# A change to a kernel

A Trainium2 kernel in raw Bass. Each change is traced through the code before it is run; then its result is given, and at the end why.

## The inputs

The reference program's inputs, by name, type and shape:

~~~text
x: float32 [32, 512, 512]
ctx_1024: float32 [32, 512, 512]
itok_SxS2_0_2016: int32 [512, 512]
L0_xattn_igate_w: float32 [8, 1536]
L0_xattn_igate_b: float32 [8]
L0_xattn_fgate_w: float32 [8, 1536]
L0_xattn_fgate_b: float32 [8]
L0_xattn_rpe: float32 [2017, 512]
L0_xattn_ln_w: float32 [512]
L0_xattn_ln_b: float32 [512]
L0_ffn_base_w: float32 [512, 512]
L0_ffn_base_b: float32 [512]
L0_ffn_gate_w: float32 [10, 512]
L0_ffn_lora_A: float32 [8, 16, 512]
L0_ffn_lora_B: float32 [8, 512, 16]
~~~

## The kernel

This version passes the check below. Parts that the changes do not touch are left out, as marked.

~~~python
from contextlib import ExitStack
import concourse.bass as bass
from concourse import mybir
P = 128
F32 = mybir.dt.float32
I32 = mybir.dt.int32
U32 = mybir.dt.uint32
ALU = mybir.AluOpType
ACT = mybir.ActivationFunctionType
AX_X = mybir.AxisListType.X
BANK = 512
LN_EPS = 1e-5
# ... lines 13 to 17 left out
        self.sem, self.steps = sem, list(steps)
# ... lines 19 to 23 left out
    def step(self, name):
        assert self.steps[self.at % self.n] == name, (name, self.steps[self.at % self.n])
        self.at += 1
        return 1
    def done(self, rnd, name, back=0):
        return rnd * self.n + ((self.BEFORE - back) * self.n + self.number[name])
class Round:
    def __init__(self, k, c):
        self.b, self.par, self.half = k * 2 + c, c % 2, k + c // 2
def build(nc, x, ctxt, hops, igate_w, igate_b, fgate_w, fgate_b, rpe, ln_w, ln_b,
          base_w, base_b, gate_w, lora_A, lora_B, out):
    B, S, DIM = x.shape
    NH = igate_w.shape[0]
    DH = DIM // NH
    KT = DIM // P
    ST = S // P
    E_ALL = gate_w.shape[0]
    E, RANK = lora_A.shape[0], lora_A.shape[1]
# ... lines 42 to 44 left out
    VG = P // B
    SEG_GROUPS = P // VG
    GROUPS = S // VG
    FG = 32
    GR = FG + NH
    Q_OFF = {3: 0, 0: 512, 2: 640, 1: 1024}
    K_OFF = {0: 0, 1: 512, 3: 896, 2: 1024}
    K_BANKS = [[0], [1, 3], [2]]
    CAUSAL = P * ST * (ST + 1) // 2
    with ExitStack() as ctx:
# ... lines 55 to 64 left out
        def bank(n, width=BANK):
            return psum[:, n * BANK:n * BANK + width]
        ident = place(P)
        base_wT = place(KT * DIM).rearrange("p (k o) -> p k o", k=KT)
        route_wT = place(KT * (ER + E_ALL)).rearrange("p (k o) -> p k o", k=KT)
        lora_bT = place(DIM)
# ... lines 71 to 108 left out
        a_all = place(NH * S).rearrange("p (h s) -> p h s", h=NH)
        hop_in = [place(CAUSAL) for _ in range(2)]
        scores = [place(CAUSAL) for _ in range(2)]
        decay = [place(CAUSAL) for _ in range(2)]
# ... lines 113 to 116 left out
        att_c = place(DIM).rearrange("p (h d) -> p h d", h=NH)
        att_sq = place(DIM).rearrange("p (h d) -> p h d", h=NH)
        x1 = [place(DIM) for _ in range(2)]
        x1_b = [place(DIM) for _ in range(2)]
        ffn_x = place(DIM)
        ffn_xT = place(DIM).rearrange("p (k s) -> p k s", k=KT)
        mixT = place(P)
        mix = place(P)
# ... lines 125 to 127 left out
        statT = [place(ST * GR).rearrange("p (t g) -> p t g", t=ST) for _ in range(2)]
# ... lines 129 to 131 left out
        head_rs = place(NH)
# ... lines 133 to 148 left out
        dve_q = Stage(sem("dve_q"), ["stats", "mean", "norm"])
        pe_q = Stage(sem("pe_q"), ["turn"])
        act_q = Stage(sem("act_q"), ["ln", "rstd", "lo", "hi"])
        gathered = [[sem(f"gathered{s}_{v}") for v in range(VG)] for s in range(ST)]
        def hop_order(nmt):
            tiles = [("turn", v, t) for v in range(VG) for t in range(nmt)]
            order = tiles[:2 * nmt]
            for v in range(VG):
                order.append(("prod", v))
                if v + 2 < VG:
                    order += tiles[(v + 2) * nmt:(v + 3) * nmt]
            return order
        def evacuated_by(nmt, step, part):
            return step[0] == "prod" or (step[1] * nmt + step[2]) % 2 == part
        pe_h, dve_h, act_h, pool_h = [], [], [], []
        for s in range(ST):
            order = hop_order(s + 1)
            pe_h.append(Stage(sem(f"pe_h{s}"), order))
            dve_h.append(Stage(sem(f"dve_h{s}"), [o for o in order if evacuated_by(s + 1, o, 0)]))
            act_h.append(Stage(sem(f"act_h{s}"), [o for o in order if evacuated_by(s + 1, o, 1)]))
            pool_h.append(Stage(sem(f"pool_h{s}"), ["index"]))
        xq_loaded = [sem(f"xq_loaded{i}") for i in range(2)]
        ctx_loaded = [sem(f"ctx_loaded{i}") for i in range(2)]
        a_stored = sem("a_stored")
        a_loaded = [sem(f"a_loaded{h}") for h in range(NH)]
        tiles = range(ST)
        heads = range(NH)
        pairs = range(NH // 2)
        dve_p = Stage(sem("dve_p"), [(n, t) for t in tiles for n in ("stats", "mean", "norm")]
                      + ["z", "abs", "min", "logf", "cum", "a", "cmax", "neg", "maxlog"])
        pe_p = Stage(sem("pe_p"), [("x", t) for t in tiles] + [("c", t) for t in tiles] + ["gates", "stats"])
        act_p = Stage(sem("act_p"), [("ln", 0), ("rstd", 0)]
                      + [s for t in range(1, ST) for s in (("x", t - 1), ("ln", t), ("rstd", t))] + [("x", ST - 1)]
# ... lines 182 to 187 stand in the diff
                dve_a_steps += [("add", h), ("mul", h)]
# ... lines 189 to 201 stand in the diff
            if h in (4, 6):
                pe_a_steps.append(("back", (h - 4) // 2))
                dve_a_steps.append(("att", (h - 4) // 2))
            if h == NH:
                pe_a_steps += [("pv", 3), ("back", 3)]
                act_a_steps.append(("att", 3))
                dve_a_steps.append(("att", 3))
        dve_a = Stage(sem("dve_a"), dve_a_steps)
        pe_a = Stage(sem("pe_a"), pe_a_steps)
        act_a = Stage(sem("act_a"), act_a_steps)
        pool_a = Stage(sem("pool_a"), [("mask", h) for h in heads])
        LAYER = [0, 1, 3, 5]
        NORM = [1, 2, 4, 6]
        ROUTE = [2, 3, 5, 7]
        BASE = [3, 4, 6, 8]
        xr_loaded = [sem(f"xr_loaded{i}") for i in range(2)]
        out_stored = [sem(f"out_stored{i}") for i in range(2)]
        dve_f_steps, act_f_steps, pe_f_steps, pool_f_steps = [], [], [], []
        for h in range(NH + 1):
            for t in tiles:
                if ROUTE[t] == h:
                    dve_f_steps.append(("norm", t))
            for t in tiles:
                if LAYER[t] == h:
                    dve_f_steps += [(n, t) for n in ("sum", "mu")]
                    act_f_steps.append(("square", t))
                    pool_f_steps += [(n, t) for n in ("x_b", "center", "scale", "weight")]
            for t in tiles:
# ... lines 230 to 242 stand in the diff
            for t in r_now:
                dve_f_steps += [(n, t) for n in ("max", "shift", "rsum", "prob", "top", "where", "which", "first",
                                                 "both", "pick", "guard", "rpick", "weight", "mix")]
                act_f_steps.append(("xT", t))
                pe_f_steps += [("turn", t), ("route", t)]
            for t in tiles:
                if NORM[t] == h:
                    act_f_steps += [("ln", t), ("rstd", t)]
            act_f_steps += [("exp", t) for t in r_now]
        dve_f = Stage(sem("dve_f"), dve_f_steps)
        act_f = Stage(sem("act_f"), act_f_steps)
        pe_f = Stage(sem("pe_f"), pe_f_steps)
        pool_f = Stage(sem("pool_f"), pool_f_steps)
        passed_total = dict.fromkeys(passed, 0)
        repeats = [1]
        def stand_alone(engine, name):
            engine.sem_inc(passed[name], 1)
            passed_total[name] += repeats[0]
# ... lines 261 to 271 left out
        for t in range(ST):
            jobs.append(([hops_f[:, u, t * P:(t + 1) * P] for u in range(ST)], P, P,
                         hopsT[:, t, :].bitcast(I32), 1.0, False))
        for k in range(KT):
            jobs.append(([base_raw[:, t, k * P:(k + 1) * P] for t in range(KT)], P, P, base_wT[:, k, :], 1.0, False))
        jobs.append(([lora_a_raw[:, k * P:(k + 1) * P] for k in range(KT)], P, ER, route_wT[:, :, 0:ER], 1.0, True))
        jobs.append(([gate_raw[0:E_ALL, k * P:(k + 1) * P] for k in range(KT)], E_ALL, E_ALL,
                     route_wT[:, :, ER:ER + E_ALL], 1.0, True))
        jobs.append(([lora_b_raw[:, t, :, :].rearrange("p e r -> p (e r)") for t in range(KT)], P, P,
# ... lines 281 to 291 left out
        def hops_over(engine):
# ... lines 293 to 295 left out
            engine.wait_ge(dve_q.sem, dve_q.done(GROUPS - 1, "norm"))
            engine.wait_ge(pe_q.sem, pe_q.done(GROUPS - 1, "turn"))
# ... lines 298 to 325 left out
        def hop_copy(engine, copy, stages, s, g, k, par, o, part):
# ... lines 327 to 330 left out
            if o[0] == "turn":
                n = v * nmt + o[2]
                engine.wait_ge(pe_h[s].sem, pe_h[s].done(g, ("prod", (v - 2) % VG), 1 if v < 2 else 0))
                copy(rowsT[v % 2][:, :, o[2] * P:(o[2] + 1) * P],
                     bank(1 + n % 2).rearrange("p (k m) -> p k m", k=KT)).then_inc(stage.sem, stage.step(o))
            else:
# ... lines 337 to 341 left out
                copy(hop_out[par][:, lo:lo + width], bank(3 + 2 * (v % 2) + i, width)).then_inc(
                    stage.sem, stage.step(o))
        @block.sync
        def _(sp):
# ... lines 346 to 371 left out
            def hop_body(s, k, last):
                width = VG * P * (s + 1)
                for par in range(2):
                    g = k * 2 + par
                    if not last:
                        gg = g + SEG_GROUPS * s
                        sp.wait_ge(dve_q.sem, dve_q.done(gg, "norm"))
# ... lines 379 to 386 left out
            def load_xq(r, t):
                sp.wait_ge(dve_p.sem, dve_p.done(r.b, ("norm", (t - 2) % ST), 1 if t < 2 else 0))
                sp.dma_start(xq[t % 2], x_tiles[r.b, t, :, :]).then_inc(xq_loaded[t % 2], 16)
            def load_hop(r, h):
                sp.wait_ge(dve_a.sem, dve_a.done(r.b, ("add", (h - 2) % NH), 1 if h < 2 else 0))
# ... lines 392 to 394 left out
            def load_a(r, h):
                sp.wait_ge(act_a.sem, act_a.done(r.b, ("exp", h), 1))
                if h == 0:
                    sp.wait_ge(a_stored, r.b * 16 + 16)
                sp.dma_start(a_all[:, h, :], a_dram[r.b, h, :].partition_broadcast(P)).then_inc(a_loaded[h], 16)
# ... lines 400 to 430 left out
        def _(pool):
            for s in range(ST):
                pool_h[s].start(pool)
            for st in (pool_p, pool_a, pool_f):
                st.start(pool)
            nc.gpsimd.memset(ident, 0.0).then_inc(pool_setup, 1)
            pool.wait_ge(pool_setup, 1)
            nc.gpsimd.affine_select(out=ident, in_=ident, compare_op=ALU.not_equal, fill=1.0, base=0,
                                    pattern=[[-1, P]], channel_multiplier=1).then_inc(pool_setup, 1)
            nc.gpsimd.memset(head_mask, 1.0).then_inc(pool_setup, 1)
            pool.wait_ge(pool_setup, 3)
            nc.gpsimd.affine_select(out=head_mask[:, 0:1], in_=head_mask[:, 0:1], compare_op=ALU.is_ge, fill=0.0,
                                    base=DH - 1, pattern=[[0, 1]], channel_multiplier=-1)
            nc.gpsimd.affine_select(out=head_mask[:, 1:2], in_=head_mask[:, 1:2], compare_op=ALU.is_ge, fill=0.0,
                                    base=-DH, pattern=[[0, 1]], channel_multiplier=1).then_inc(pool_setup, 1)
            nc.gpsimd.iota(experts.bitcast(I32), pattern=[[1, E_ALL]], base=0,
                           channel_multiplier=0).then_inc(pool_setup, 1)
            pool.wait_ge(pool_setup, 5)
            pool.wait_ge(setup_evac, len(jobs))
            def hop_body(s, k, last):
                nmt = s + 1
                for par in range(2):
# ... lines 453 to 455 left out
                    pool.wait_ge(pe_h[s].sem, pe_h[s].done(g, ("turn", VG - 1, nmt - 1), 2))
                    stand_alone(pool, "pool")
                    nc.gpsimd.tensor_copy(here, groups[:, g + SEG_GROUPS * s, 0:nmt, :]).then_inc(
                        pool_h[s].sem, pool_h[s].step("index"))
                    pool.wait_ge(pool_h[s].sem, pool_h[s].done(g, "index"))
                    for v in range(VG):
                        pool.wait_ge(pe_h[s].sem, pe_h[s].done(g, ("turn", v, nmt - 1), 1))
                        stand_alone(pool, "pool")
                        for t in range(nmt):
                            nc.gpsimd.indirect_dma_start(
                                out=rows[v][:, t, :], out_offset=None, in_=rpe[:, :],
                                in_offset=bass.IndirectOffsetOnAxis(ap=here[:, t, v:v + 1].bitcast(U32), axis=0),
                            ).then_inc(gathered[s][v], 16)
# ... lines 469 to 484 stand in the diff
                            nc.gpsimd.tensor_tensor(x_res[t % 2], x_res[t % 2], ln_b_all, ALU.add).then_inc(
                                pool_f.sem, pool_f.step(("x_b", t)))
                            pool.wait_ge(dve_f.sem, dve_f.done(rf.b, ("mu", t)))
                            pool.wait_ge(dve_f.sem, dve_f.done(rf.b, ("x1", (t - 1) % ST), 1 if t < 1 else 0))
                            nc.gpsimd.tensor_tensor(att_c, att[rf.par][:, t, :, :],
                                                    head_mu.unsqueeze(2).to_broadcast([P, NH, DH]), ALU.add).then_inc(
                                pool_f.sem, pool_f.step(("center", t)))
                            pool.wait_ge(act_f.sem, act_f.done(rf.b, ("head_rs", t)))
                            nc.gpsimd.tensor_tensor(att_c, att_c, head_rs.unsqueeze(2).to_broadcast([P, NH, DH]),
                                                    ALU.mult).then_inc(pool_f.sem, pool_f.step(("scale", t)))
                            pool.wait_ge(pool_f.sem, pool_f.done(rf.b, ("scale", t)))
                            flat = att_c.rearrange("p h d -> p (h d)")
                            nc.gpsimd.tensor_tensor(flat, flat, ln_w1, ALU.mult).then_inc(
                                pool_f.sem, pool_f.step(("weight", t)))
                    for t in tiles:
                        if rf and NORM[t] == h:
                            pool.wait_ge(dve_f.sem, dve_f.done(rf.b, ("x1", t)))
                            pool.wait_ge(dve_f.sem, dve_f.done(rf.b, ("out", (t - 2) % ST), 1 if t < 2 else 0))
                            nc.gpsimd.tensor_tensor(x1_b[t % 2], x1[t % 2], base_b_all, ALU.add).then_inc(
                                pool_f.sem, pool_f.step(("x1_b", t)))
                    for k, at in enumerate((5, 6, 7, 8)):
                        if rp and h == at:
                            pool.wait_ge(pe_a.sem, pe_a.done(rp.b, ("qk", 2 * k + 1), 1))
                            pool.wait_ge(act_p.sem, act_p.done(rp.b, ("x", ST - 1)))
                            stand_alone(pool, "pool")
# ... lines 510 to 516 left out
        def _(act):
            def rstd(stage, rnd, ln, power, dst, variance, scale=1.0):
                nc.scalar.activation(dst, variance, ACT.Ln, bias=eps_col, scale=scale).then_inc(
                    stage.sem, stage.step(ln))
                act.wait_ge(stage.sem, stage.done(rnd, ln))
                nc.scalar.activation(dst, dst, ACT.Exp, scale=-0.5).then_inc(stage.sem, stage.step(power))
# ... lines 523 to 532 left out
            def stats(g):
                act.wait_ge(dve_q.sem, dve_q.done(g, "mean"))
                rstd(act_q, g, "ln", "rstd", x_stats[:, 7:8], x_stats[:, 7:8])
            def turned(par, g):
                act.wait_ge(pe_q.sem, pe_q.done(g, "turn"))
                src = bank(0).rearrange("p (k b) -> p k b", b=B)
                dst = q_diag[par].rearrange("p (k e b) -> p k e b", e=2, b=B)
                for e, name in enumerate(("lo", "hi")):
                    rows_e = slice(e * DH, (e + 1) * DH)
                    nc.scalar.copy(dst[rows_e, :, e, :], src[rows_e]).then_inc(act_q.sem, act_q.step(name))
            act.wait_ge(dve_setup, 4)
            queries(0, 0)
            def hop_body(s, k, last):
                nmt = s + 1
                for par in range(2):
                    g = k * 2 + par
                    for o in hop_order(nmt):
                        ahead = g + (SEG_GROUPS * s + 1)
                        if o == ("prod", 1) and not (last and par):
                            stats(ahead)
# ... lines 553 to 555 left out
                        if evacuated_by(nmt, o, 1):
                            hop_copy(act, nc.scalar.copy, act_h, s, g, k, par, o, 1)
            hop_segments(act, hop_body)
            hops_over(act)
            def run(rp, ra, rf):
                def prepared(t, what):
                    act.wait_ge(pe_p.sem, pe_p.done(rp.b, (what, t)))
                    src = bank(6).rearrange("p (k s) -> p k s", k=KT)
                    if what == "x":
                        if t == 0:
                            act.wait_ge(pool_p.sem, pool_p.done(rp.b, ("pad", KT - 1), 1))
                            act.wait_ge(pe_p.sem, pe_p.done(rp.b, "gates", 1))
                        nc.scalar.copy(qT[:, :, t * P:(t + 1) * P], src).then_inc(act_p.sem, act_p.step(("x", t)))
                    else:
                        if t == 0:
                            act.wait_ge(pe_a.sem, pe_a.done(rp.b, ("qk", NH - 1), 2))
                        nc.scalar.mul(kT[rp.par][:, :, t * P:(t + 1) * P], src, K_SCALE).then_inc(
                            act_p.sem, act_p.step(("c", t)))
                def gates():
                    act.wait_ge(dve_p.sem, dve_p.done(rp.b, "abs"))
                    nc.scalar.activation(g_l[0:NH, :], g_l[0:NH, :], ACT.Exp, scale=-1.0).then_inc(
                        act_p.sem, act_p.step("exp"))
                    act.wait_ge(act_p.sem, act_p.done(rp.b, "exp"))
                    nc.scalar.activation(g_l[0:NH, :], g_l[0:NH, :], ACT.Ln, bias=1.0).then_inc(
                        act_p.sem, act_p.step("ln"))
                def floors():
# ... lines 582 to 614 stand in the diff
                            act.wait_ge(pe_a.sem, pe_a.done(ra.b, ("turn", g, n)))
                            if n == 0:
                                before = (g - 3) // 2 if g >= 3 else NH // 2 - 1
                                act.wait_ge(pe_a.sem, pe_a.done(ra.b, ("pv", before), 1 if g < 3 else 0))
                            lo = K_OFF[group[0]]
                            width = sum(P * (ST - j) for j in group)
# ... lines 621 to 626 stand in the diff
                            rstd(act_f, rf.b, ("head_ln", t), ("head_rs", t), head_rs, head_rs, 1.0 / DH)
                    for t in tiles:
                        if rf and ROUTE[t] == h:
                            act.wait_ge(pe_f.sem, pe_f.done(rf.b, ("turn", t)))
                            act.wait_ge(pe_f.sem, pe_f.done(rf.b, ("base", (t - 1) % ST), 1 if t < 1 else 0))
                            nc.scalar.copy(ffn_xT.rearrange("p k s -> p (k s)"), bank(7)).then_inc(
                                act_f.sem, act_f.step(("xT", t)))
                    if rp and 1 <= h <= ST:
                        prepared(h - 1, "x")
                    if rp and h == 4:
                        prepared(0, "c")
# ... lines 638 to 641 left out
                    if ra:
                        p = {3: 0, 5: 1, 7: 2, 8: 3}.get(h)
                        if p is not None:
                            act.wait_ge(pe_a.sem, pe_a.done(ra.b, ("pv", p)))
                            nc.scalar.copy(attT, bank(5)).then_inc(act_a.sem, act_a.step(("att", p)))
                    for t in tiles:
                        if rf and NORM[t] == h:
                            act.wait_ge(dve_f.sem, dve_f.done(rf.b, ("mean", t)))
                            rstd(act_f, rf.b, ("ln", t), ("rstd", t), f_stats[:, 7:8], f_stats[:, 7:8])
                    if rp and h < ST:
                        act.wait_ge(dve_p.sem, dve_p.done(rp.b, ("mean", h)))
                        st = xq_stats[h % 2]
                        rstd(act_p, rp.b, ("ln", h), ("rstd", h), st[:, 7:8], st[:, 7:8])
                    for t in tiles:
                        if rf and ROUTE[t] == h:
                            act.wait_ge(dve_f.sem, dve_f.done(rf.b, ("shift", t)))
                            nc.scalar.activation(probs, logits, ACT.Exp, accum_out=route[:, 1:2]).then_inc(
                                act_f.sem, act_f.step(("exp", t)))
# ... lines 660 to 663 left out
        def _(dve):
# ... lines 665 to 679 left out
            nc.vector.tensor_tensor(mgate_sum[0:GR, :], mgate_raw[0:GR, DIM:2 * DIM], mgate_raw[0:GR, 2 * DIM:3 * DIM],
                                    ALU.add).then_inc(dve_setup, 1)
            nc.vector.tensor_scalar(ln_w1, ln_w1, 1.0, None, ALU.add).then_inc(dve_setup, 1)
            nc.vector.tensor_copy(experts, experts.bitcast(I32)).then_inc(dve_setup, 1)
            for n, (srcs, rows_in, cols, dst, scale, split) in enumerate(jobs):
# ... lines 685 to 688 left out
                nc.vector.tensor_scalar(dst, src, scale, None, ALU.mult).then_inc(setup_evac, 1)
            dve.wait_ge(setup_evac, len(jobs))
            def query_stats(par, g, half):
                dve.wait_ge(x_group_loaded[par], half * 64 + 64)
                nc.vector.bn_stats(x_stats[:, 0:6], x_group[par]).then_inc(dve_q.sem, dve_q.step("stats"))
                dve.wait_ge(dve_q.sem, dve_q.done(g, "stats"))
                stand_alone(dve, "dve")
                nc.vector.bn_aggr(x_stats[:, 6:8], x_stats[:, 0:6]).then_inc(dve_q.sem, dve_q.step("mean"))
            def query_norm(par, g):
                dve.wait_ge(act_q.sem, act_q.done(g, "rstd"))
                dve.wait_ge(pe_q.sem, pe_q.done(g, "turn", 1))
                nc.vector.tensor_scalar(x_norm, x_group[par], x_stats[:, 6:7], x_stats[:, 7:8], ALU.subtract,
                                        ALU.mult).then_inc(dve_q.sem, dve_q.step("norm"))
# ... lines 702 to 719 left out
            def run(rp, ra, rf):
                def stats_query(t):
                    st = xq_stats[t % 2]
                    dve.wait_ge(xq_loaded[t % 2], rp.b * 32 + 16 * (t // 2 + 1))
                    nc.vector.bn_stats(st[:, 0:6], xq[t % 2]).then_inc(dve_p.sem, dve_p.step(("stats", t)))
                    dve.wait_ge(dve_p.sem, dve_p.done(rp.b, ("stats", t)))
# ... lines 726 to 732 left out
                                            ALU.mult).then_inc(dve_p.sem, dve_p.step(("norm", t)))
# ... lines 734 to 744 left out
                def gates_2():
                    G = bank(6)
                    dve.wait_ge(act_p.sem, act_p.done(rp.b, "ln"))
# ... lines 748 to 751 left out
                    dve.wait_ge(act_p.sem, act_p.done(rp.b, "floor", 1))
                    nc.vector.tensor_tensor_scan(g_c[0:NH, :], one[0:NH, :].to_broadcast([NH, S]), g_m[0:NH, :], 0.0, ALU.mult,
                                                 ALU.add).then_inc(dve_p.sem, dve_p.step("cum"))
# ... lines 755 to 763 left out
                    dve.wait_ge(pe_p.sem, pe_p.done(rp.b, "stats", 1))
                    nc.vector.tensor_scalar(g_rows[0:NH, :], g_z[0:NH, :], -1.0, None, ALU.mult).then_inc(
                        dve_p.sem, dve_p.step("neg"))
                    nc.vector.tensor_tensor(g_c[0:NH, :], g_c[0:NH, :], g_z[0:NH, :], ALU.add).then_inc(
                        dve_p.sem, dve_p.step("maxlog"))
                def head_out(p):
                    dve.wait_ge(pe_a.sem, pe_a.done(ra.b, ("back", p)))
                    dve.wait_ge(dve_a.sem, dve_a.done(ra.b, ("rden", p)))
                    dve.wait_ge(pool_f.sem, pool_f.done(ra.b, ("center", ST - 1), 2))
                    dve.wait_ge(dve_f.sem, dve_f.done(ra.b, ("sum", ST - 1), 2))
                    src = bank(5).rearrange("p (t h d) -> p t h d", t=ST, h=2)
                    nc.vector.tensor_tensor(att[ra.par][:, :, 2 * p:2 * p + 2, :], src,
                                            rden[:, :, 2 * p:2 * p + 2].unsqueeze(3).to_broadcast([P, ST, 2, DH]),
                                            ALU.mult).then_inc(dve_a.sem, dve_a.step(("att", p)))
                for h in range(NH + 1):
                    if ra and h < NH:
# ... lines 780 to 782 left out
                        dve.wait_ge(pe_a.sem, pe_a.done(ra.b, ("turn", (h - 2) % NH, 2), 1 if h < 2 else 0))
                        nc.vector.tensor_tensor(scores[b], psum[:, 0:CAUSAL], hop_in[b], ALU.add).then_inc(
                            dve_a.sem, dve_a.step(("add", h)))
# ... lines 786 to 789 left out
                    for t in tiles:
                        if rf and ROUTE[t] == h:
                            dve.wait_ge(act_f.sem, act_f.done(rf.b, ("rstd", t)))
                            dve.wait_ge(pe_f.sem, pe_f.done(rf.b, ("turn", (t - 1) % ST), 1 if t < 1 else 0))
                            nc.vector.tensor_scalar(ffn_x, x1[t % 2], f_stats[:, 6:7], f_stats[:, 7:8], ALU.subtract,
                                                    ALU.mult).then_inc(dve_f.sem, dve_f.step(("norm", t)))
                    for t in tiles:
                        if rf and LAYER[t] == h:
                            dve.wait_ge(pool_f.sem, pool_f.done(rf.b, ("center", (t - 1) % ST), 1 if t < 1 else 0))
                            dve.wait_ge(dve_a.sem, dve_a.done(rf.b, ("att", 3)))
                            nc.vector.tensor_reduce(head_mu, att[rf.par][:, t, :, :], AX_X, ALU.add).then_inc(
# ... lines 801 to 804 left out
                    if ra and h < NH:
                        dve.wait_ge(pool_a.sem, pool_a.done(ra.b, ("mask", h)))
                        dve.wait_ge(dve_a.sem, dve_a.done(ra.b, ("add", h)))
                        for i in range(ST):
                            part = slice(Q_OFF[i], Q_OFF[i] + P * (i + 1))
                            last = nc.vector.tensor_tensor_reduce(scores[b][:, part], scores[b][:, part],
                                                                  decay[b][:, part], 1.0, 0.0, ALU.mult, ALU.add,
                                                                  row_sum[:, i, h:h + 1])
                        last.then_inc(dve_a.sem, dve_a.step(("mul", h)))
                        if h % 2:
                            p = h // 2
                            two = slice(2 * p, 2 * p + 2)
                            dve.wait_ge(dve_a.sem, dve_a.done(ra.b, ("mul", h)))
                            dve.wait_ge(act_p.sem, act_p.done(ra.b, "stats"))
                            nc.vector.scalar_tensor_tensor(rden[:, :, two], row_sum[:, :, two], -1.0,
                                                           statT[ra.par][:, :, FG + 2 * p:FG + 2 * p + 2],
                                                           ALU.mult, ALU.max).then_inc(
                                dve_a.sem, dve_a.step(("den", p)))
                            dve.wait_ge(dve_a.sem, dve_a.done(ra.b, ("den", p)))
                            nc.vector.tensor_tensor(rden[:, :, two], rden[:, :, two], row_sum[:, :, two],
                                                    ALU.max).then_inc(dve_a.sem, dve_a.step(("abs", p)))
                            dve.wait_ge(dve_a.sem, dve_a.done(ra.b, ("abs", p)))
                            nc.vector.tensor_scalar(rden[:, :, two], rden[:, :, two], NORM_EPS, None,
                                                    ALU.add).then_inc(dve_a.sem, dve_a.step(("eps", p)))
                            dve.wait_ge(dve_a.sem, dve_a.done(ra.b, ("eps", p)))
                            nc.vector.reciprocal(rden[:, :, two], rden[:, :, two]).then_inc(
                                dve_a.sem, dve_a.step(("rden", p)))
                    for t in tiles:
                        if rf and NORM[t] == h:
                            i = t % 2
                            dve.wait_ge(pool_f.sem, pool_f.done(rf.b, ("weight", t)))
                            dve.wait_ge(pool_f.sem, pool_f.done(rf.b, ("x1_b", (t - 2) % ST), 1 if t < 2 else 0))
                            nc.vector.tensor_tensor(x1[i], att_c.rearrange("p h d -> p (h d)"), x_res[i],
                                                    ALU.add).then_inc(dve_f.sem, dve_f.step(("x1", t)))
                            dve.wait_ge(dve_f.sem, dve_f.done(rf.b, ("x1", t)))
                            nc.vector.bn_stats(f_stats[:, 0:6], x1[i]).then_inc(dve_f.sem, dve_f.step(("stats", t)))
                            dve.wait_ge(dve_f.sem, dve_f.done(rf.b, ("stats", t)))
                            stand_alone(dve, "dve")
# ... lines 843 to 854 stand in the diff
                            dve.wait_ge(pool_f.sem, pool_f.done(rf.b, ("x1_b", t)))
                            dve.wait_ge(out_stored[i], rf.b * 32 + 16 * (t // 2) + 32)
                            nc.vector.tensor_tensor(out_tile[i], bank(7), x1_b[i], ALU.add).then_inc(
# ... lines 858 to 863 stand in the diff
                    if ra:
                        for p in {4: [0], 6: [1], 8: [2, 3]}.get(h, []):
                            head_out(p)
                    if rp and h == 5:
                        gates_1()
            def router(rf, t):
                Z = bank(7)[:, 0:ER + E_ALL]
                mx, se, rse, den, dz, rd = (route[:, c:c + 1] for c in range(6))
                top8, where8, which = route[:, 8:16], route[:, 16:24].bitcast(U32), route[:, 24:26]
                picked, mask, weight = route[:, 28:28 + E_ALL], route[:, 40:40 + E_ALL], route[:, 52:52 + E]
                def then(name):
                    dve.wait_ge(dve_f.sem, dve_f.done(rf.b, (name, t)))
                dve.wait_ge(pe_f.sem, pe_f.done(rf.b, ("route", t)))
                nc.vector.tensor_reduce(mx, Z[:, ER:ER + E_ALL], AX_X, ALU.max).then_inc(
# ... lines 878 to 881 left out
                dve.wait_ge(act_f.sem, act_f.done(rf.b, ("exp", t)))
# ... lines 883 to 886 left out
                stand_alone(dve, "dve")
                nc.vector.max(top8, probs).then_inc(dve_f.sem, dve_f.step(("top", t)))
                then("top")
                stand_alone(dve, "dve")
# ... lines 891 to 894 left out
                nc.vector.tensor_scalar(mask, experts, which[:, 0:1], None, ALU.is_equal).then_inc(
                    dve_f.sem, dve_f.step(("first", t)))
                then("first")
                nc.vector.scalar_tensor_tensor(picked, experts, which[:, 1:2], mask, ALU.is_equal, ALU.add).then_inc(
                    dve_f.sem, dve_f.step(("both", t)))
                then("both")
                nc.vector.tensor_tensor_reduce(weight, probs[:, 0:E], picked[:, 0:E], 1.0, 0.0, ALU.mult, ALU.add,
                                               den).then_inc(dve_f.sem, dve_f.step(("pick", t)))
                then("pick")
                nc.vector.scalar_tensor_tensor(dz, den, 0.0, den, ALU.is_le, ALU.add).then_inc(
# ... lines 905 to 911 left out
                dve.wait_ge(pe_f.sem, pe_f.done(rf.b, ("mix", (t - 1) % ST), 1 if t < 1 else 0))
                nc.vector.tensor_tensor(mix.rearrange("p (e r) -> p e r", e=E),
                                        Z[:, 0:ER].rearrange("p (e r) -> p e r", e=E),
                                        weight.unsqueeze(2).to_broadcast([P, E, RANK]), ALU.mult).then_inc(
                    dve_f.sem, dve_f.step(("mix", t)))
# ... lines 917 to 919 left out
        def _(pe):
# ... lines 921 to 935 left out
            def queries(g):
                pe.wait_ge(dve_q.sem, dve_q.done(g, "norm"))
# ... lines 938 to 940 left out
                last.then_inc(pe_q.sem, pe_q.step("turn"))
# ... lines 942 to 980 left out
            def run(rp, ra, rf):
                def prepare(what, t):
                    if what == "x":
                        pe.wait_ge(dve_p.sem, dve_p.done(rp.b, ("norm", t)))
                        before = ("x", t - 1) if t else "stats"
                        pe.wait_ge(act_p.sem, act_p.done(rp.b, before, 0 if t else 1))
                        src = xq_norm
                    else:
                        if t == 0:
                            pe.wait_ge(ctx_loaded[rp.par], rp.half * 16 + 16)
                        pe.wait_ge(act_p.sem, act_p.done(rp.b, ("c", t - 1) if t else ("x", ST - 1)))
# ... lines 992 to 994 left out
                    last.then_inc(pe_p.sem, pe_p.step((what, t)))
                def gates():
                    pe.wait_ge(act_p.sem, act_p.done(rp.b, ("c", ST - 1)))
                    n = 0
                    for w, src in ((gate_qT, qT), (gate_cT, kT[rp.par])):
                        for k in range(KT):
                            last = nc.tensor.matmul(bank(6)[0:GR, :], w[:, k, :], src[:, k, :],
                                                    start=(n == 0), stop=(n == 2 * KT - 1))
                            n += 1
                    last.then_inc(pe_p.sem, pe_p.step("gates"))
                def gate_stats():
                    pe.wait_ge(dve_p.sem, dve_p.done(rp.b, "maxlog"))
                    pe.wait_ge(act_p.sem, act_p.done(rp.b, "floor"))
                    for t in tiles:
                        last = nc.tensor.transpose(bank(6)[:, t * P:(t + 1) * P], g_rows[:, t * P:(t + 1) * P], ident)
                    last.then_inc(pe_p.sem, pe_p.step("stats"))
                def values(p):
                    for h in (2 * p, 2 * p + 1):
                        pe.wait_ge(act_a.sem, act_a.done(ra.b, ("turn", h, 2)))
                    pe.wait_ge(dve_a.sem, dve_a.done(ra.b, ("att", (p - 1) % 4), 1 if p < 1 else 0))
# ... lines 1015 to 1023 left out
                def values_back(p):
                    pe.wait_ge(act_a.sem, act_a.done(ra.b, ("att", p)))
                    for i in range(ST):
                        last = nc.tensor.transpose(bank(5)[:, i * P:(i + 1) * P], attT[:, i * P:(i + 1) * P], ident)
                    last.then_inc(pe_a.sem, pe_a.step(("back", p)))
                for h in range(NH + 1):
                    if ra and h < NH:
                        pe.wait_ge(dve_a.sem, dve_a.done(ra.b, ("add", (h - 1) % NH), 1 if h < 1 else 0))
                        pe.wait_ge(pool_p.sem, pool_p.done(ra.b, ("pad", h // 2)))
                        if h == 0:
                            pe.wait_ge(act_p.sem, act_p.done(ra.b, ("c", ST - 1)))
                        for i in range(ST):
                            last = nc.tensor.matmul(psum[:, Q_OFF[i]:Q_OFF[i] + P * (i + 1)],
                                                    q_padT[:, h // 2, h % 2, i * P:(i + 1) * P],
                                                    kT[ra.par][:, h // 2, 0:P * (i + 1)], start=True, stop=True)
# ... lines 1039 to 1055 stand in the diff
                            pe.wait_ge(dve_a.sem, dve_a.done(ra.b, ("mul", g)))
                            before = 3 * g + n - 2
                            pe.wait_ge(act_a.sem, act_a.done(ra.b, ("turn", before // 3 % NH, before % 3),
                                                             1 if before < 0 else 0))
                            at = 0
                            for j in group:
                                for i in range(j, ST):
                                    last = nc.tensor.transpose(
                                        bank(3 + (3 * g + n) % 2)[:, at:at + P],
                                        scores[g % 2][:, Q_OFF[i] + P * j:Q_OFF[i] + P * (j + 1)], ident)
# ... lines 1066 to 1078 stand in the diff
                        prepare("c", 0)
                        prepare("c", 1)
                    if rp and h == 5:
# ... lines 1082 to 1087 stand in the diff
                        if h in (4, 6):
                            values_back((h - 4) // 2)
                    if ra and h == NH:
                        values(3)
                        values_back(3)
                    for t in tiles:
                        if rf and ROUTE[t] == h:
                            pe.wait_ge(act_f.sem, act_f.done(rf.b, ("xT", t)))
                            pe.wait_ge(dve_f.sem, dve_f.done(rf.b, ("mix", (t - 1) % ST), 1 if t < 1 else 0))
                            for k in range(KT):
                                last = nc.tensor.matmul(bank(7)[:, 0:ER + E_ALL], ffn_xT[:, k, :],
                                                        route_wT[:, k, :], start=(k == 0), stop=(k == KT - 1))
                            last.then_inc(pe_f.sem, pe_f.step(("route", t)))
# ... lines 1101 to 1105 left out
def kernel(**inputs):
# ... lines 1107 to 1112 left out
    for name in _INS:
        a = _np.ascontiguousarray(inputs[name])
        arrays[f"in_{name}_dram"] = a
        args.append(nc.dram_tensor(f"in_{name}_dram", a.shape, _mybir.dt.from_np(a.dtype), kind="ExternalInput").ap())
    for i, (shape, dtype) in enumerate(_OUTS):
        dt = _mybir.dt.from_np(_np.dtype(dtype))
        args.append(nc.dram_tensor(f"out_{i}_dram", shape, dt, kind="ExternalOutput").ap())
# ... lines 1120 to 1122 left out
~~~

## The check

Each version is built for the chip and then run in the instruction-level simulator with its race detector on. The run must end, and the outputs must be finite and agree with the reference within bounds. A version can fail by a data race, a semaphore race, a deadlock, NaN or inf, wrong values, a read of memory that it has not written, or a refusal by the build. The simulator fills memory that was never written with NaN and refuses most reads of bytes that still belong to an earlier tile.

## Change 1, to the kernel above

~~~diff
--- before.py
+++ after.py
@@ -182,6 +182,7 @@
                       + [("c", t) for t in tiles] + ["exp", "ln", "floor", "stats"])
         pool_p = Stage(sem("pool_p"), [("pad", k) for k in range(KT)])
         hop_loaded = [sem(f"hop_loaded{i}") for i in range(2)]
+        AHEAD = [[0, 1]] + [[h + 1] for h in range(1, NH - 1)] + [[], []]
         dve_a_steps, pe_a_steps, act_a_steps = [], [], []
         for h in range(NH + 1):
             if h < NH:
@@ -189,13 +190,13 @@
                 if h % 2:
                     dve_a_steps += [(n, h // 2) for n in ("den", "abs", "eps", "rden")]
                 pe_a_steps.append(("qk", h))
-                act_a_steps.append(("exp", h))
             if h == NH:
                 pe_a_steps.append(("back", 2))
                 dve_a_steps.append(("att", 2))
             if h:
                 pe_a_steps += [("turn", h - 1, t) for t in range(3)]
                 act_a_steps += [("turn", h - 1, t) for t in range(3)]
+            act_a_steps += [("exp", g) for g in AHEAD[h]]
             if h in (3, 5, 7):
                 pe_a_steps.append(("pv", (h - 3) // 2))
                 act_a_steps.append(("att", (h - 3) // 2))
@@ -230,13 +231,13 @@
                 if NORM[t] == h:
                     dve_f_steps += [(n, t) for n in ("x1", "stats", "mean")]
                     pool_f_steps.append(("x1_b", t))
-            dve_f_steps += [("sq_sum", t) for t in tiles if LAYER[t] == h]
             b_now = [t for t in tiles if BASE[t] == h]
             r_now = [t for t in tiles if ROUTE[t] == h]
             for t in b_now:
                 dve_f_steps.append(("out", t))
                 act_f_steps.append(("mixT", t))
                 pe_f_steps += [("mix", t), ("base", t)]
+            dve_f_steps += [("sq_sum", t) for t in tiles if LAYER[t] == h]
             for t in tiles:
                 if LAYER[t] == h:
                     act_f_steps += [("head_ln", t), ("head_rs", t)]
@@ -469,16 +470,19 @@
             hop_segments(pool, hop_body)
             hops_over(pool)
             def run(rp, ra, rf):
+                def mask_future(h):
+                    pool.wait_ge(act_a.sem, act_a.done(ra.b, ("exp", h)))
+                    d = decay[h % 2]
+                    stand_alone(pool, "pool")
+                    for part in (d[:, 3 * P:5 * P].rearrange("p (a s) -> p a s", a=2),
+                                 d[:, 6 * P:10 * P].rearrange("p (a s) -> p a s", a=2)[:, :, P:2 * P]):
+                        last = nc.gpsimd.affine_select(out=part, in_=part, compare_op=ALU.is_ge, fill=0.0, base=0,
+                                                       pattern=[[0, 2], [-1, P]], channel_multiplier=1)
+                    last.then_inc(pool_a.sem, pool_a.step(("mask", h)))
                 for h in range(NH + 1):
-                    if ra and h < NH:
-                        pool.wait_ge(act_a.sem, act_a.done(ra.b, ("exp", h)))
-                        d = decay[h % 2]
-                        stand_alone(pool, "pool")
-                        for part in (d[:, 3 * P:5 * P].rearrange("p (a s) -> p a s", a=2),
-                                     d[:, 6 * P:10 * P].rearrange("p (a s) -> p a s", a=2)[:, :, P:2 * P]):
-                            last = nc.gpsimd.affine_select(out=part, in_=part, compare_op=ALU.is_ge, fill=0.0, base=0,
-                                                           pattern=[[0, 2], [-1, P]], channel_multiplier=1)
-                        last.then_inc(pool_a.sem, pool_a.step(("mask", h)))
+                    if ra:
+                        for g in AHEAD[h]:
+                            mask_future(g)
                     for t in tiles:
                         if rf and LAYER[t] == h:
                             pool.wait_ge(xr_loaded[t % 2], rf.b * 32 + 16 * (t // 2 + 1))
@@ -582,33 +586,17 @@
                     act.wait_ge(dve_p.sem, dve_p.done(rp.b, "maxlog"))
                     nc.scalar.activation(g_rows[FG:GR, :], g_c[0:NH, :], ACT.Exp, scale=-1.0).then_inc(
                         act_p.sem, act_p.step("floor"))
+                def head_decay(h):
+                    act.wait_ge(a_loaded[h], ra.b * 16 + 16)
+                    if h == 0:
+                        act.wait_ge(act_p.sem, act_p.done(ra.b, "stats"))
+                    act.wait_ge(dve_a.sem, dve_a.done(ra.b, ("mul", (h - 2) % NH), 1 if h < 2 else 0))
+                    for i in range(ST):
+                        last = nc.scalar.activation(decay[h % 2][:, Q_OFF[i]:Q_OFF[i] + P * (i + 1)],
+                                                    a_all[:, h, 0:P * (i + 1)], ACT.Exp,
+                                                    bias=statT[ra.par][:, i, h:h + 1])
+                    last.then_inc(act_a.sem, act_a.step(("exp", h)))
                 for h in range(NH + 1):
-                    if ra and h < NH:
-                        act.wait_ge(a_loaded[h], ra.b * 16 + 16)
-                        if h == 0:
-                            act.wait_ge(act_p.sem, act_p.done(ra.b, "stats"))
-                        act.wait_ge(dve_a.sem, dve_a.done(ra.b, ("mul", (h - 2) % NH), 1 if h < 2 else 0))
-                        for i in range(ST):
-                            last = nc.scalar.activation(decay[h % 2][:, Q_OFF[i]:Q_OFF[i] + P * (i + 1)],
-                                                        a_all[:, h, 0:P * (i + 1)], ACT.Exp,
-                                                        bias=statT[ra.par][:, i, h:h + 1])
-                        last.then_inc(act_a.sem, act_a.step(("exp", h)))
-                    if rp and h == 7:
-                        floors()
-                        act.wait_ge(pe_p.sem, pe_p.done(rp.b, "stats"))
-                        act.wait_ge(act_a.sem, act_a.done(rp.b, ("exp", NH - 1), 2))
-                        act.wait_ge(dve_a.sem, dve_a.done(rp.b, ("den", NH // 2 - 1), 2))
-                        nc.scalar.copy(statT[rp.par], bank(6).rearrange("p (t s) -> p t s", t=ST)[:, :, 0:GR]).then_inc(act_p.sem, act_p.step("stats"))
-                    for t in tiles:
-                        if rf and LAYER[t] == h:
-                            act.wait_ge(pool_f.sem, pool_f.done(rf.b, ("center", t)))
-                            act.wait_ge(dve_f.sem, dve_f.done(rf.b, ("sq_sum", (t - 1) % ST), 1 if t < 1 else 0))
-                            nc.scalar.square(att_sq, att_c).then_inc(act_f.sem, act_f.step(("square", t)))
-                    for t in tiles:
-                        if rf and BASE[t] == h:
-                            act.wait_ge(pe_f.sem, pe_f.done(rf.b, ("mix", t)))
-                            act.wait_ge(pe_f.sem, pe_f.done(rf.b, ("base", (t - 1) % ST), 1 if t < 1 else 0))
-                            nc.scalar.copy(mixT, bank(7, P)).then_inc(act_f.sem, act_f.step(("mixT", t)))
                     if ra and h:
                         g = h - 1
                         for n, group in enumerate(K_BANKS):
@@ -621,6 +609,25 @@
                             nc.scalar.copy(scoresT[g % 3][:, lo:lo + width],
                                            bank(3 + (3 * g + n) % 2, width)).then_inc(
                                 act_a.sem, act_a.step(("turn", g, n)))
+                    if ra:
+                        for g in AHEAD[h]:
+                            head_decay(g)
+                    if rp and h == 7:
+                        floors()
+                        act.wait_ge(pe_p.sem, pe_p.done(rp.b, "stats"))
+                        act.wait_ge(act_a.sem, act_a.done(rp.b, ("exp", NH - 1), 2))
+                        act.wait_ge(dve_a.sem, dve_a.done(rp.b, ("den", NH // 2 - 1), 2))
+                        nc.scalar.copy(statT[rp.par], bank(6).rearrange("p (t s) -> p t s", t=ST)[:, :, 0:GR]).then_inc(act_p.sem, act_p.step("stats"))
+                    for t in tiles:
+                        if rf and LAYER[t] == h:
+                            act.wait_ge(pool_f.sem, pool_f.done(rf.b, ("center", t)))
+                            act.wait_ge(dve_f.sem, dve_f.done(rf.b, ("sq_sum", (t - 1) % ST), 1 if t < 1 else 0))
+                            nc.scalar.square(att_sq, att_c).then_inc(act_f.sem, act_f.step(("square", t)))
+                    for t in tiles:
+                        if rf and BASE[t] == h:
+                            act.wait_ge(pe_f.sem, pe_f.done(rf.b, ("mix", t)))
+                            act.wait_ge(pe_f.sem, pe_f.done(rf.b, ("base", (t - 1) % ST), 1 if t < 1 else 0))
+                            nc.scalar.copy(mixT, bank(7, P)).then_inc(act_f.sem, act_f.step(("mixT", t)))
                     for t in tiles:
                         if rf and LAYER[t] == h:
                             act.wait_ge(dve_f.sem, dve_f.done(rf.b, ("sq_sum", t)))
@@ -843,12 +850,6 @@
                             nc.vector.bn_aggr(f_stats[:, 6:8], f_stats[:, 0:6]).then_inc(
                                 dve_f.sem, dve_f.step(("mean", t)))
                     for t in tiles:
-                        if rf and LAYER[t] == h:
-                            dve.wait_ge(act_f.sem, act_f.done(rf.b, ("square", t)))
-                            dve.wait_ge(pool_f.sem, pool_f.done(rf.b, ("scale", (t - 1) % ST), 1 if t < 1 else 0))
-                            nc.vector.tensor_reduce(head_rs, att_sq, AX_X, ALU.add).then_inc(
-                                dve_f.sem, dve_f.step(("sq_sum", t)))
-                    for t in tiles:
                         if rf and BASE[t] == h:
                             i = t % 2
                             dve.wait_ge(pe_f.sem, pe_f.done(rf.b, ("base", t)))
@@ -858,6 +859,12 @@
                                 dve_f.sem, dve_f.step(("out", t)))
                     if rp and h < ST:
                         stats_query(h)
+                    for t in tiles:
+                        if rf and LAYER[t] == h:
+                            dve.wait_ge(act_f.sem, act_f.done(rf.b, ("square", t)))
+                            dve.wait_ge(pool_f.sem, pool_f.done(rf.b, ("scale", (t - 1) % ST), 1 if t < 1 else 0))
+                            nc.vector.tensor_reduce(head_rs, att_sq, AX_X, ALU.add).then_inc(
+                                dve_f.sem, dve_f.step(("sq_sum", t)))
                     for t in tiles:
                         if rf and ROUTE[t] == h:
                             router(rf, t)
@@ -1039,17 +1046,6 @@
                         last.then_inc(pe_a.sem, pe_a.step(("qk", h)))
                     if ra and h == NH:
                         values_back(2)
-                    if rp and h == 7:
-                        gate_stats()
-                    for t in tiles:
-                        if rf and BASE[t] == h:
-                            pe.wait_ge(dve_f.sem, dve_f.done(rf.b, ("mix", t)))
-                            nc.tensor.transpose(bank(7)[:, 0:P], mix, ident).then_inc(pe_f.sem, pe_f.step(("mix", t)))
-                            pe.wait_ge(act_f.sem, act_f.done(rf.b, ("mixT", t)))
-                            for k in range(KT):
-                                nc.tensor.matmul(bank(7), ffn_xT[:, k, :], base_wT[:, k, :], start=(k == 0), stop=False)
-                            nc.tensor.matmul(bank(7), mixT, lora_bT, start=False, stop=True).then_inc(
-                                pe_f.sem, pe_f.step(("base", t)))
                     if ra and h:
                         g = h - 1
                         for n, group in enumerate(K_BANKS):
@@ -1066,13 +1062,16 @@
                                     at += P
                             last.then_inc(pe_a.sem, pe_a.step(("turn", g, n)))
                     for t in tiles:
-                        if rf and ROUTE[t] == h:
-                            pe.wait_ge(dve_f.sem, dve_f.done(rf.b, ("norm", t)))
-                            pe.wait_ge(dve_f.sem, dve_f.done(rf.b, ("out", (t - 1) % ST), 1 if t < 1 else 0))
+                        if rf and BASE[t] == h:
+                            pe.wait_ge(dve_f.sem, dve_f.done(rf.b, ("mix", t)))
+                            nc.tensor.transpose(bank(7)[:, 0:P], mix, ident).then_inc(pe_f.sem, pe_f.step(("mix", t)))
+                            pe.wait_ge(act_f.sem, act_f.done(rf.b, ("mixT", t)))
                             for k in range(KT):
-                                last = nc.tensor.transpose(bank(7)[:, k * P:(k + 1) * P],
-                                                           ffn_x[:, k * P:(k + 1) * P], ident)
-                            last.then_inc(pe_f.sem, pe_f.step(("turn", t)))
+                                nc.tensor.matmul(bank(7), ffn_xT[:, k, :], base_wT[:, k, :], start=(k == 0), stop=False)
+                            nc.tensor.matmul(bank(7), mixT, lora_bT, start=False, stop=True).then_inc(
+                                pe_f.sem, pe_f.step(("base", t)))
+                    if rp and h == 7:
+                        gate_stats()
                     if rp and 1 <= h <= ST:
                         prepare("x", h - 1)
                     if rp and h == 4:
@@ -1082,6 +1081,14 @@
                         prepare("c", 2)
                         prepare("c", 3)
                         gates()
+                    for t in tiles:
+                        if rf and ROUTE[t] == h:
+                            pe.wait_ge(dve_f.sem, dve_f.done(rf.b, ("norm", t)))
+                            pe.wait_ge(dve_f.sem, dve_f.done(rf.b, ("out", (t - 1) % ST), 1 if t < 1 else 0))
+                            for k in range(KT):
+                                last = nc.tensor.transpose(bank(7)[:, k * P:(k + 1) * P],
+                                                           ffn_x[:, k * P:(k + 1) * P], ident)
+                            last.then_inc(pe_f.sem, pe_f.step(("turn", t)))
                     if ra:
                         if h in (3, 5, 7):
                             values((h - 3) // 2)
~~~

### Trace

1. Hunks in order.
 - New list `AHEAD`: head indices per trip.
 - `act_a_steps`: `("exp", h)` moves behind the turn steps and runs one head ahead.
 - `dve_f_steps`: `("sq_sum", t)` moves behind `("out", t)`.
 - Pool: the mask block becomes `mask_future(g)`, run for `AHEAD[h]`; it touches `decay`, `act_a`, `pool_a`.
 - Act: `head_decay`; the `turn` copies (banks 3, 4 to `scoresT`) now come first, then decay, floors, `square`, `mixT`.
 - DVE: the `sq_sum` reduction (`att_sq` to `head_rs`) moves behind `out` and `stats_query`.
 - PE: `gate_stats` (bank 6) and the BASE block (bank 7) move behind the score turns; the ROUTE `turn` (bank 7) moves behind `prepare` and `gates`.

2. Size of `AHEAD`. `rden` and the `h in (4, 6)` / `{3: 0, 5: 1, 7: 2, 8: 3}` tables fix four head pairs, so NH = 8. The list is [0,1], [2], [3], [4], [5], [6], [7], [], []: nine entries for h = 0..8. Every head 0..7 appears once, in order, so `pool_a` keeps its order mask 0..7.

3. Does the `act_a` list match the code? At h = 0: exp 0, exp 1. At h = 1: turn(0,0..2), exp 2. At h = 3: turn(2,·), exp 4, att 0. At h = 8: turn(7,·), nothing, att 3. The scalar code runs turns, `head_decay`, then the `attT` copy. The `Stage.step` assertion is met.

4. Is `decay` overwritten too early? exp(h+1) at trip h writes `decay[(h+1) % 2]`, whose last reader is mul(h-1). `head_decay` waits `("mul", (h - 2) % NH)` of its own index, which is mul(h-1). For exp 0 and exp 1 the waits are mul 6 and mul 7 of the round before. The mask for the older head precedes that mul through `pool_a.done(ra.b, ("mask", h))`. No overlap there.

5. `a_all` and `statT` for exp 1. `a_loaded[1]` is waited at `ra.b * 16 + 16`; `statT` is covered by exp 0's wait on `"stats"`, earlier on the same queue. The sync engine's issue order of `load_a` is in left-out lines; nothing is rested on it.

6. `dve_f` order. At h = 3 the list gives norm(1), sum/mu(2), out(0), sq_sum(2), then the router steps of 1. The code gives norm, sum/mu, mul, out, `stats_query`, sq_sum, router. These agree. Can out(0) at h = 3 stall sq_sum? out(0) needs base(0), which needs mixT(0); Act does square(2) first, which needs center(2) from Pool, which needs mu(2), already issued by DVE ahead of out. Then mixT runs, and only afterwards does Act wait for sq_sum(2). No cycle.

7. Pool at trip h waits exp(h+1), which Act issues after turn(h-1). That turn needs PE's transpose, which needs mul(h-1), which needs mask(h-1), an earlier Pool trip. Then center, scale and weight follow. At h = 1, center(1) needs x1(0), behind mul(1), and mask(1) was done at h = 0. Closed by the second element of `[[0, 1]]`.

8. `gate_stats` at h = 7: PE now runs turn(6,·) first; Act also runs turn(6,·) before `floors()`. turn(6,2) on PE needs Act's turn(6,0), which precedes floors. No BASE entry equals 7. The two queues agree.

9. PE's BASE block against Act. PE: turns, mix, wait mixT, base. Act: turns, exp, square, mixT. Same order, fine.

10. The ROUTE turn's new place. PE at trip h now runs `prepare("x", h - 1)`, then `prepare("c", ...)`, then at h = 5 `prepare("c", 2)`, `prepare("c", 3)`, `gates()`, and only then the ROUTE transposes with `pe_f.step(("turn", t))`. Act keeps, in its own trip, `act.wait_ge(pe_f.sem, pe_f.done(rf.b, ("turn", t)))` and the `ffn_xT` copy ahead of `prepared(h - 1, "x")` and ahead of the "c" copies. Does any prepare need an Act copy of the same trip?
 - h = 2, ROUTE[0] = 2: `prepare("x", 1)` needs Act x(0), from trip 1. PE passes, does turn(0), Act does xT, then x(1). Fine.
 - h = 3, ROUTE[1] = 3: x(2) needs x(1), from trip 2. Fine.
 - h = 4: no ROUTE entry. `prepare("c", 0)` needs x(3), copied at Act's trip 4 with no xT in front. Fine.
 - h = 5, ROUTE[2] = 5: `prepare("c", 2)` needs c(1). `prepare("c", 3)` needs `act_p.done(rp.b, ("c", 2))`, the copy of c(2).

11. Where does Act copy c(2)? Lines 638 to 641 are left out, but the position is bounded by printed lines. c(2) waits `pe_p.done(rp.b, ("c", 2))`, and PE issues that at its trip 5, after turn(4,2). That transpose waits Act's turn(4,0), which Act issues at its trip 5. So c(2) on Act cannot stand in trip 4 in either version. In Act's trip 5 everything ahead of xT is printed: score turns, decay, square, `rstd`. None is a "c" copy. So c(2) stands behind xT of t = 2 (or in a later trip).

12. The wait chain at h = 5: PE holds at `prepare("c", 3)` for Act's c(2); Act holds at xT(2) for `pe_f` turn(2); PE's turn(2) stands behind `prepare("c", 3)` and `gates()`. Each sequencer runs its own stream in program order; the Trainium skill (Architecture) states that each engine has its own instruction stream and program counter and that they meet only through semaphores. Could another increment satisfy either wait? `act_p` and `pe_f` are stepped only by Act and PE, each one at a time in list order, so no. In the earlier order the ROUTE turn stood before `prepare`, matching Act.

13. Are rp and rf both live in one run? `gathered` holds ST × VG semaphores with ST = 4 and VG = P // B. B = 2 would give 256 for this list alone, beyond the 256 of a NeuronCore with all the others, so B is larger. The arguments `run(rp, ra, rf)` are three pipeline stages of successive rounds, so with three or more rounds a run with all three is reached.

14. Weighing. Steps 2 to 9 show no race. The cycle of steps 10 to 12 holds on every schedule at the first full run, trip 5: PE waits for Act's c(2), Act waits for PE's turn(2). The forecast is a deadlock, before any output can be compared.

Verdict before the run: it deadlocks (chance of passing: 3 in 100).

### Result

The version deadlocked.

~~~text
DeadlockException: Deadlock detected!
simulate(): machine quiescent with 14 timeline(s) still parked — deadlock:
  Core 0: PE waits for ACT, ACT waits for PE.
  The program has branches, so an instruction said to be still to come may never run.
  Core 0: PE is stuck at I-10124 (Matmult, kernel.py:1001): act_p (Sem163) is 94 and must be >= 95. ACT I-3699 (Activation, kernel.py:523) adds 1 on each pass of its loop, and ACT is stuck in that loop at I-3983; 39 more instructions would add to it.
  Core 0: ACT is stuck at I-3983 (RegisterAlu, just before kernel.py:639): pe_f (Sem177) is 40 and must be >= 41. PE I-9910 (Matmult, kernel.py:1089) adds 1 on each pass of its loop, and PE is stuck in that loop at I-10124; 63 more instructions would add to it.
  Core 0: SP is stuck at I-11419 (FusedRegOps, just before kernel.py:414): dve_p (Sem161) is 96 and must be >= 102. DVE I-5931 (BNStats, kernel.py:731) adds 1 on each pass of its loop, and DVE is stuck in that loop at I-6427; 41 more instructi
~~~

## Trying a fix

Steps 10 to 12 found this cycle. PE, stuck in `prepare("c", 3)`, needs `act_p` 95, which is c(2) with `act_p` at 94. ACT, ahead of its `ffn_xT` copy, needs `pe_f` 41, which is turn(2) with `pe_f` at 40.

~~~diff
--- before.py
+++ after.py
@@ -1078,8 +1078,4 @@
                         prepare("c", 0)
                         prepare("c", 1)
-                    if rp and h == 5:
-                        prepare("c", 2)
-                        prepare("c", 3)
-                        gates()
                     for t in tiles:
                         if rf and ROUTE[t] == h:
@@ -1090,4 +1086,8 @@
                                                            ffn_x[:, k * P:(k + 1) * P], ident)
                             last.then_inc(pe_f.sem, pe_f.step(("turn", t)))
+                    if rp and h == 5:
+                        prepare("c", 2)
+                        prepare("c", 3)
+                        gates()
                     if ra:
                         if h in (3, 5, 7):
~~~

PE now issues turn(2) ahead of `prepare("c", 3)`, so Act can copy xT(2) and then c(2). The turn stays behind `prepare("x", h - 1)`, which waits only for the Act copy of an earlier trip, and the `pe_f` list keeps its order. No semaphore or tile is added. The remaining risk is a fault in trips 6 to 8 of the full run, or in left-out lines, that this deadlock hid; the printed waits show none. Chance of passing: 88 in 100.

The patched version passed the check.

The pass bears out the cycle and its cure; the patched version was not run on a chip. At trips 2 and 3 the ROUTE turn stays behind `prepare("x", h - 1)`; only at trip 5 is the later place given up. Between `prepare("c", 2)` and `prepare("c", 3)` looks open too, untried. "which waits only for the Act copy of an earlier trip" is false: that prepare also waits for `dve_p` `("norm", t)`.

## Why change 1 failed

The rule comes from the code and the Trainium skill's Architecture page: each engine has its own instruction stream, linked to the others only by semaphores. A wait cycle across two streams in opposite order never clears. Before the change, PE issued the ROUTE turn ahead of every `prepare` of its trip, in Act's own order.

On a chip. By the same rule a chip would hang too; not run.

The trace in hindsight. The forecast was right. Steps 10 to 12 decided it, tracing both streams through trip 5 and naming the very pair in the message. Step 11 touched left-out lines but bounded c(2) from printed ones; the stall and the pass agree with it. Step 13 inferred that rp and rf live together from the arguments of `run`, whose calls are not printed; the stall settles it. With 20 `act_p` steps and 16 `pe_f` steps a round, the counts put rp two rounds ahead of rf if both lists share one `BEFORE`, which is not printed. "The first full run" in step 14 fits them.

To carry over. When a block that signals another engine is moved behind a wait, walk the streams through each trip in which the block runs, and check that what the wait needs does not itself stand, directly or through further engines, behind a wait for the moved signal.
